# Two load semaphores for the stacked rank operands, and a rearranged tail: order of the last PE sums, residual add of the second half, and the queues of the output stores

A Trainium2 kernel in raw Bass, reviewed for correctness before it was run.

## The reference

~~~python
import numpy as np
import jax
import jax.numpy as jnp
def _softmax(x, axis=-1):
    return jax.nn.softmax(x, axis=axis)
def _gelu(x):
    return jax.nn.gelu(x, approximate=True)
def _silu(x):
    return jax.nn.silu(x)
def _sigmoid(x):
    return jax.nn.sigmoid(x)
def _layernorm(x, axis=-1, eps=1e-05):
    m = jnp.mean(x, axis=axis, keepdims=True)
    v = jnp.var(x, axis=axis, keepdims=True)
    return (x - m) / jnp.sqrt(v + eps)
def _scatter_add(tgt, idx, src, axis=0):
    return tgt.at[idx].add(src)
def _segment_sum(src, seg, n):
    return jax.ops.segment_sum(src, seg, n)
kernel_name = 'mk_cond_resid_d4_seqx_r8_d51918'
def setup_inputs(seed: int=0):
    np.random.seed(seed)
    _w = jnp.asarray
    def _rec_inputs():
        import jax
        import jax.numpy as jnp
        _rk = jax.random.key(seed)
        x = -0.000125 + 0.9999 * jax.random.normal(jax.random.fold_in(_rk, 1), (8, 128, 512), jnp.float32)
        _lenS = 128 - jax.random.randint(jax.random.fold_in(_rk, 7), (8,), 0, max(1, 128 // 4) + 1, jnp.int32)
        _lenS2 = 128 - jax.random.randint(jax.random.fold_in(_rk, 8), (8,), 0, max(1, 128 // 4) + 1, jnp.int32)
        itok_B_0_7 = jax.random.randint(jax.random.fold_in(_rk, 11), (8,), 0, 8, jnp.int32)
        condB_codebook = -0.0625 + 0.715345 * jax.random.normal(jax.random.fold_in(_rk, 12), (8,), jnp.float32)
        itok_B_2_6 = jax.random.randint(jax.random.fold_in(_rk, 13), (8,), 2, 7, jnp.int32)
        itok_B_3_7 = jax.random.randint(jax.random.fold_in(_rk, 14), (8,), 3, 8, jnp.int32)
        return (x, itok_B_0_7, condB_codebook, itok_B_2_6, itok_B_3_7)
    x, itok_B_0_7, condB_codebook, itok_B_2_6, itok_B_3_7 = _rec_inputs()
    def _L0_cond_setup():
        import jax, jax.numpy as jnp
        import numpy as np
        TOP_K = 2
        LANG_BIAS = 5.0
        SCALING = 32.0 / 16.0
        LANGUAGE_PAD_ID = -1
        key = jax.random.key(seed)
        ks = jax.random.split(key, 6)
        B, T, D, O, E, R = (4, 256, 512, 512, 8, 16)
        x = jax.random.normal(ks[0], (B, T, D), dtype=jnp.float32)
        language_ids = jax.random.randint(ks[1], (B,), 0, E).astype(jnp.int64)
        W = jax.random.normal(ks[2], (O, D), dtype=jnp.float32) * (1.0 / np.sqrt(D))
        Wr = jax.random.normal(ks[3], (E, D), dtype=jnp.float32) * (1.0 / np.sqrt(D))
        A = jax.random.normal(ks[4], (E, R, D), dtype=jnp.float32) * (1.0 / np.sqrt(D))
        Bm = jax.random.normal(ks[5], (O, R), dtype=jnp.float32) * 0.0
        Bm = jnp.broadcast_to(Bm, (E, O, R)) + jax.random.normal(ks[5], (E, O, R), dtype=jnp.float32) * 0.02
        return {'x': x, 'language_ids': language_ids, 'W': W, 'Wr': Wr, 'A': A, 'B': Bm}
    _L0_cond_all = _L0_cond_setup()
    _L0_cond_in = {k: v for k, v in _L0_cond_all.items() if k in ('W', 'Wr', 'A', 'B')}
    del _L0_cond_all
    def _L1_cond_setup():
        import jax, jax.numpy as jnp
        import numpy as np
        GROUP = 128
        LORA_ALPHA = 32.0
        LORA_RANK = 64
        key = jax.random.key(seed)
        k1, k2, k3, k4 = jax.random.split(key, 4)
        O, I = (512, 512)
        x = jax.random.normal(k1, (4, 256, I), dtype=jnp.float32)
        weight = jax.random.normal(k2, (O, I), dtype=jnp.float32) * 0.02
        wg = weight.reshape(O, I // GROUP, GROUP)
        scale_log = jnp.log(jnp.clip(jnp.max(jnp.abs(wg), axis=2, keepdims=True), 1e-05))
        codebook = jnp.array([-1.0, -0.25, 0.0, 1.0], dtype=jnp.float32)
        lora_A = jax.random.normal(k3, (LORA_RANK, I), dtype=jnp.float32) * 0.02
        lora_B = jax.random.normal(k4, (O, LORA_RANK), dtype=jnp.float32) * 0.02
        return {'x': x, 'weight': weight, 'scale_log': scale_log, 'codebook': codebook, 'lora_A': lora_A, 'lora_B': lora_B}
    _L1_cond_all = _L1_cond_setup()
    _L1_cond_in = {k: v for k, v in _L1_cond_all.items() if k in ('weight', 'scale_log', 'lora_A', 'lora_B')}
    del _L1_cond_all
    def _L2_cond_setup():
        import jax, jax.numpy as jnp
        import numpy as np
        B, N, H, F = (4, 64, 512, 1376)
        L, R, RANK = (1, 16, 16)
        SCALE = 0.5
        key = jax.random.key(seed)
        ks = jax.random.split(key, 12)
        nrm = lambda k, shape, fan: jax.random.normal(k, shape, jnp.float32) * fan ** (-0.5)
        inp = {'x': jax.random.normal(ks[0], (B, N, H), jnp.float32), 'W_gate': nrm(ks[1], (F, H), H), 'W_up': nrm(ks[2], (F, H), H), 'W_down': nrm(ks[3], (H, F), F), 'A_gate': nrm(ks[4], (L, R, RANK, H), H), 'B_gate': nrm(ks[5], (L, R, F, RANK), RANK), 'A_up': nrm(ks[6], (L, R, RANK, H), H), 'B_up': nrm(ks[7], (L, R, F, RANK), RANK), 'A_down': nrm(ks[8], (L, R, RANK, F), F), 'B_down': nrm(ks[9], (L, R, H, RANK), RANK), 'lora_indices': jax.random.randint(ks[10], (B,), 0, R), 'layer_idx': 0}
        return inp
    _L2_cond_all = _L2_cond_setup()
    _L2_cond_in = {k: v for k, v in _L2_cond_all.items() if k in ('W_gate', 'W_up', 'W_down', 'A_gate', 'B_gate', 'A_up', 'B_up', 'A_down', 'B_down')}
    del _L2_cond_all
    def _L3_cond_setup():
        import jax, jax.numpy as jnp
        import numpy as np
        RANK = 16
        ALPHA = 16.0
        SCALING = ALPHA / RANK
        N_ADAPTERS = 8
        IN_F = 512
        OUT_F = 512
        BATCH = 4
        SEQ = 256
        key = jax.random.key(seed)
        kx, ka, kb, ki = jax.random.split(key, 4)
        x = jax.random.normal(kx, (BATCH, SEQ, IN_F), dtype=jnp.float32)
        A = jax.random.normal(ka, (N_ADAPTERS, OUT_F, RANK), dtype=jnp.float32) * 0.02
        B = jax.random.normal(kb, (N_ADAPTERS, RANK, IN_F), dtype=jnp.float32) * 0.02
        adapter_ids = jax.random.randint(ki, (BATCH,), 0, N_ADAPTERS, dtype=jnp.int32)
        return {'x': x, 'A': A, 'B': B, 'adapter_ids': adapter_ids}
    _L3_cond_all = _L3_cond_setup()
    _L3_cond_in = {k: v for k, v in _L3_cond_all.items() if k in ('A', 'B')}
    del _L3_cond_all
    return {'x': x, 'itok_B_0_7': itok_B_0_7, 'condB_codebook': condB_codebook, 'itok_B_2_6': itok_B_2_6, 'itok_B_3_7': itok_B_3_7, 'L0_cond_W': _L0_cond_in['W'], 'L0_cond_Wr': _L0_cond_in['Wr'], 'L0_cond_A': _L0_cond_in['A'], 'L0_cond_B': _L0_cond_in['B'], 'L1_cond_weight': _L1_cond_in['weight'], 'L1_cond_scale_log': _L1_cond_in['scale_log'], 'L1_cond_lora_A': _L1_cond_in['lora_A'], 'L1_cond_lora_B': _L1_cond_in['lora_B'], 'L2_cond_W_gate': _L2_cond_in['W_gate'], 'L2_cond_W_up': _L2_cond_in['W_up'], 'L2_cond_W_down': _L2_cond_in['W_down'], 'L2_cond_A_gate': _L2_cond_in['A_gate'], 'L2_cond_B_gate': _L2_cond_in['B_gate'], 'L2_cond_A_up': _L2_cond_in['A_up'], 'L2_cond_B_up': _L2_cond_in['B_up'], 'L2_cond_A_down': _L2_cond_in['A_down'], 'L2_cond_B_down': _L2_cond_in['B_down'], 'L3_cond_A': _L3_cond_in['A'], 'L3_cond_B': _L3_cond_in['B']}
def reference(x, itok_B_0_7, condB_codebook, itok_B_2_6, itok_B_3_7, L0_cond_W, L0_cond_Wr, L0_cond_A, L0_cond_B, L1_cond_weight, L1_cond_scale_log, L1_cond_lora_A, L1_cond_lora_B, L2_cond_W_gate, L2_cond_W_up, L2_cond_W_down, L2_cond_A_gate, L2_cond_B_gate, L2_cond_A_up, L2_cond_B_up, L2_cond_A_down, L2_cond_B_down, L3_cond_A, L3_cond_B):
    import jax
    import jax.numpy as jnp
    def _L0_cond_ref(x, language_ids, W, Wr, A, B):
        import jax, jax.numpy as jnp
        import numpy as np
        TOP_K = 2
        LANG_BIAS = 5.0
        SCALING = 32.0 / 16.0
        LANGUAGE_PAD_ID = -1
        base = jnp.einsum('btd,od->bto', x, W)
        E = Wr.shape[0]
        logits = jnp.einsum('btd,ed->bte', x.astype(jnp.float32), Wr.astype(jnp.float32))
        expert_targets = language_ids
        valid = expert_targets >= 0
        tgt = jnp.where(valid, expert_targets, 0)
        bias = jax.nn.one_hot(tgt, E, dtype=logits.dtype) * LANG_BIAS
        bias = jnp.where(valid[:, None], bias, 0.0)
        logits = logits + bias[:, None, :]
        topw, topi = jax.lax.top_k(logits, TOP_K)
        weights = jax.nn.softmax(topw, axis=-1)
        gates = jnp.sum(jax.nn.one_hot(topi, E, dtype=weights.dtype) * weights[..., None], axis=-2)
        gates = gates.astype(x.dtype)
        h = jnp.einsum('btd,erd->bter', x, A)
        lora_out = jnp.einsum('bter,bte,eor->bto', h, gates, B)
        return base + SCALING * lora_out
    def _L1_cond_ref(x, weight, scale_log, codebook, lora_A, lora_B):
        import jax, jax.numpy as jnp
        import numpy as np
        GROUP = 128
        LORA_ALPHA = 32.0
        LORA_RANK = 64
        O, I = weight.shape
        lora_delta = lora_B @ lora_A * (LORA_ALPHA / LORA_RANK)
        cb = codebook / jnp.clip(jnp.max(jnp.abs(codebook)), 1e-08)
        scale = jnp.exp(scale_log)
        wg = (weight + lora_delta).reshape(O, I // GROUP, GROUP)
        normalized = wg / scale
        thresholds = (cb[:-1] + cb[1:]) * 0.5
        idx = jnp.searchsorted(thresholds, normalized, side='left')
        quantized = cb[idx]
        w = jax.lax.stop_gradient(quantized - normalized) + normalized
        w_q = (w * scale).reshape(O, I)
        w_eff = w_q + lora_delta
        return x @ w_eff.T
    def _L2_cond_ref(x, W_gate, W_up, W_down, A_gate, B_gate, A_up, B_up, A_down, B_down, lora_indices, layer_idx):
        import jax, jax.numpy as jnp
        import numpy as np
        B, N, H, F = (4, 64, 512, 1376)
        L, R, RANK = (1, 16, 16)
        SCALE = 0.5
        def lora_add(base, inp, A, B):
            Ab = A[layer_idx][lora_indices]
            Bb = B[layer_idx][lora_indices]
            t = jnp.einsum('bri,bni->bnr', Ab, inp)
            return base + jnp.einsum('bor,bnr->bno', Bb, t) * SCALE
        gate = lora_add(jnp.einsum('bnh,fh->bnf', x, W_gate), x, A_gate, B_gate)
        up = lora_add(jnp.einsum('bnh,fh->bnf', x, W_up), x, A_up, B_up)
        act = jax.nn.silu(gate) * up
        down = lora_add(jnp.einsum('bnf,hf->bnh', act, W_down), act, A_down, B_down)
        return down
    def _L3_cond_ref(x, A, B, adapter_ids):
        import jax, jax.numpy as jnp
        import numpy as np
        RANK = 16
        ALPHA = 16.0
        SCALING = ALPHA / RANK
        N_ADAPTERS = 8
        IN_F = 512
        OUT_F = 512
        BATCH = 4
        SEQ = 256
        B_sel = B[adapter_ids]
        A_sel = A[adapter_ids]
        Bx = jnp.einsum('bni,bri->bnr', x, B_sel)
        out = jnp.einsum('bnr,bor->bno', Bx, A_sel)
        return out * SCALING
    x = x + _L0_cond_ref(x, itok_B_0_7, L0_cond_W, L0_cond_Wr, L0_cond_A, L0_cond_B)
    x = x + _L1_cond_ref(x, L1_cond_weight, L1_cond_scale_log, condB_codebook, L1_cond_lora_A, L1_cond_lora_B)
    x = x + _L2_cond_ref(x, L2_cond_W_gate, L2_cond_W_up, L2_cond_W_down, L2_cond_A_gate, L2_cond_B_gate, L2_cond_A_up, L2_cond_B_up, L2_cond_A_down, L2_cond_B_down, itok_B_2_6, 0)
    x = x + _L3_cond_ref(x, L3_cond_A, L3_cond_B, itok_B_3_7)
    return x
_drawn_inputs = setup_inputs
def setup_inputs(seed=0):
    import zlib
    import numpy as np
    out = dict(_drawn_inputs(seed))
    spreads = {}
    factors = {'L0_cond_Wr': 4.213}
    for name, (base, spread) in spreads.items():
        noise = np.random.default_rng([zlib.crc32(name.encode()), seed]).standard_normal(out[name].shape)
        drawn = base * np.exp(spread * noise) if base else spread * noise
        out[name] = jnp.asarray(drawn.astype(out[name].dtype))
    for name, factor in factors.items():
        out[name] = (out[name] * factor).astype(out[name].dtype)
    return out
~~~

## The kernel before

This version passed the check below.

Parts that the change does not touch are left out, as marked.

~~~python
from contextlib import ExitStack
import concourse.bass as bass
from concourse import mybir
ALU = mybir.AluOpType
ACT = mybir.ActivationFunctionType
AX_X = mybir.AxisListType.X
F32 = mybir.dt.float32
F32R = mybir.dt.float32r
BF16 = mybir.dt.bfloat16
I32 = mybir.dt.int32
P = 128
D = 512
KC = D // P
NB = 8
BT = 128
TOK = NB * BT
H = TOK // 2
HB = NB // 2
E = 8
R = 16
R1 = 64
NCB = 8
F = 1376
NJ = -(-F // P)
FP = NJ * P
AW = E * R + E
G4 = 4
STACKED = 2 * G4 * R
UP_PARTS = 16 * 12
GATE, UP, TDOWN, SPARE, DOWN = 0, 1, 2, 3, 4
def program(nc, t):
    with ExitStack() as ctx:
        cursor = [-(-nc.sbuf_base // 64) * 64]
        def sb(name, shape, dt=F32, at=None):
            n = 4
            for s in shape[1:]:
                n *= s
            off = cursor[0] if at is None else at
            if at is None:
                cursor[0] += -(-n // 64) * 64
            return nc.alloc_sbuf_tensor_at(name, list(shape), dt, offset=off)
        def sem(name):
            return ctx.enter_context(nc.semaphore(name))
        ps = ctx.enter_context(nc.psum_tensor("ps", [P, 8, 512], F32))
        y = sb("y", [P, KC, TOK])
        y_hi = sb("y_hi", [P, KC, TOK], F32R)
        y_lo = sb("y_lo", [P, KC, TOK], F32R)
        aw = sb("aw", [P, KC, AW])
        consts = sb("consts", [P, P + 2 * H + 2 * E + 2])
# ... lines 50 to 91 left out
        KB = 1024
# ... lines 93 to 97 left out
        ad = sb("ad", [P, 2, HB, G4, R], F32R, at=region + 28 * KB)
        dn_hi = sb("dn_hi", [P, KC, H], F32R, at=region)
        dn_lo = sb("dn_lo", [P, KC, H], F32R, at=region + 8 * KB)
        act_hi = sb("act_hi", [P, 2, H], F32R, at=region2 + 16 * KB)
        act_lo = sb("act_lo", [P, 2, H], F32R, at=region2 + 20 * KB)
# ... lines 103 to 117 left out
        bd = sb("bd", [P, 4, D], F32R)
        a3r = sb("a3r", [P, 2, D])
        a3 = sb("a3", [P, 4, D], F32R)
        b3r = sb("b3r", [P, NB, KC, R])
        b_part = sb("b_part", [P, D])
        b3 = sb("b3", [P, KC, NB, G4, R], F32R, at=early)
        idx = sb("idx", [1, 2 * NB], I32)
        ident_r = sb("ident_r", [P, P], F32R)
        idle = sb("idle", [P, 512], BF16)
        assert cursor[0] <= nc.sbuf_usable_end
        ld_aw, ld_l1, ld_c, ld_masks, ld_cb, ld_slog, ld_lang, ld_w1, ld_w0, ld_b0, ld_idx = (
            sem(n) for n in ("ld_aw", "ld_l1", "ld_c", "ld_masks", "ld_cb", "ld_slog", "ld_lang", "ld_w1", "ld_w0", "ld_b0", "ld_idx"))
        ld_x = [sem("ld_x0"), sem("ld_x1")]
        ld_ag, ld_ad, ld_b3 = sem("ld_ag"), sem("ld_ad"), sem("ld_b3")
        ld_bd, ld_a3 = sem("ld_bd"), sem("ld_a3")
        ld_wgu = [sem("ld_wgu0"), sem("ld_wgu1")]
        ld_wd = [sem("ld_wd0"), sem("ld_wd1")]
        ld_bl = [sem("ld_bl0"), sem("ld_bl1")]
        ld_t, st_out = sem("ld_t"), sem("st_out")
        s_delta, s_hlog, s_l0, s_ght, s_w1t, s_l1 = (
            sem(n) for n in ("s_delta", "s_hlog", "s_l0", "s_ght", "s_w1t", "s_l1"))
        s_ta, s_g, s_u, s_d, s_td, s_dn, s_t3, s_o3 = (
            sem(n) for n in ("s_ta", "s_g", "s_u", "s_d", "s_td", "s_dn", "s_t3", "s_o3"))
        a_dc, a_es, a_exp, a_yh, a_w0, a_b0, a_gh, a_w1t = (
            sem(n) for n in ("a_dc", "a_es", "a_exp", "a_yh", "a_w0", "a_b0", "a_gh", "a_w1t"))
        a_th, a_silu, a_ah, a_wg, a_wd, a_bl = (sem(n) for n in ("a_th", "a_silu", "a_ah", "a_wg", "a_wd", "a_bl"))
        v_chain, v_rs, v_cb, v_dm, v_gate, v_y, v_yl, v_w0, v_gh, v_q, v_w1t = (
            sem(n) for n in ("v_chain", "v_rs", "v_cb", "v_dm", "v_gate", "v_y", "v_yl", "v_w0",
                             "v_gh", "v_q", "v_w1t"))
        v_step, a_step, p_yl, p_b0, v_w, v_idle, a_l1, v_l1, a_ident, a_dn, v_dn, a_out = (sem(n) for n in ("v_step", "a_step", "p_yl", "p_b0", "v_w", "v_idle", "a_l1", "v_l1",
                                                      "a_ident", "a_dn", "v_dn", "a_out"))
        v_tm, v_tl, v_act, v_al, v_wg, v_wd, v_ad, v_bl, v_out = (
            sem(n) for n in ("v_tm", "v_tl", "v_act", "v_al", "v_wg", "v_wd", "v_ad", "v_bl", "v_out"))
        p_chain, p_n, p_w, p_ag, p_ad, p_bd, p_a3, p_b3 = (
            sem(n) for n in ("p_chain", "p_n", "p_w", "p_ag", "p_ad", "p_bd", "p_a3", "p_b3"))
        def by_group(v, o):
            return v[:, KC * o:KC * (o + 1)].unsqueeze(2).to_broadcast([P, KC, P])
        def groups(v):
            return v.rearrange("p (g n) -> p g n", g=KC)
        def half(h):
            return slice(h * H, (h + 1) * H)
        y_lo_by = {0: (v_yl, KC), 1: (p_yl, KC), 2: (p_yl, 2 * KC), 3: (p_yl, 3 * KC)}
# ... lines 160 to 166 left out
        def _(sp):
# ... lines 168 to 170 left out
            def load_x(h):
                for c in range(0, KC, 2):
                    sp.dma_start(y[:, c:c + 2, half(h)], xv[:, c:c + 2, half(h)]).then_inc(ld_x[h], 16)
            sp.dma_start(lora1[:], t["lora1"].rearrange("r (u n) -> r u n", u=2)).then_inc(ld_l1, 16)
            sp.dma_start(cbk[:], t["cb"].partition_broadcast(P)).then_inc(ld_cb, 16)
# ... lines 176 to 217 left out
            def load_wgu(j, q, s, h):
                if not (isinstance(q, int) and q == 0):
                    sp.wait_ge(a_wg, 2 * q + s - 1)
                    sp.wait_ge(v_wg, 2 * q + s - 1)
                    sp.wait_ge(v_bl, 2 * q + s - 1)
                sp.dma_start(wgu[:, s], t["wgu"][bass.ds(j, 1)].rearrange("j p n -> (j p) n")).then_inc(ld_wgu[s], 16)
                for b in range(HB):
                    src = t["bgu"][bass.ds(bl_idx[HB * h + b], 1), bass.ds(j, 1)].rearrange("a j r n -> (a j r) n")
                    sp.dma_start(grouped(blr[:, s, b // 2].rearrange("p u f -> p (u f)"), b % 2),
                                 repeated(src)).then_inc(ld_bl[s], 16)
            def load_wd(j, q, s):
                if not (isinstance(q, int) and q == 0):
                    sp.wait_ge(a_wd, 2 * q + s - 1)
                    sp.wait_ge(v_wd, 2 * q + s - 1)
                sp.dma_start(wd[:, s], t["wd"][bass.ds(j, 1)].rearrange("j p n -> (j p) n")).then_inc(ld_wd[s], 16)
            def stack_up(h):
                sp.wait_ge(a_th, h + 1)
                sp.wait_ge(v_tl, h + 1)
                for u, dst in enumerate((tg, tu)):
                    for b in range(2):
                        to, row = b * G4 * R, (u * 2 + b) * 2 * R
                        for src, rows, at_ in ((t_hi, 2 * R, 0), (t_hi, R, 2 * R), (t_lo, R, 3 * R)):
                            sp.dma_start(dst[to + at_:to + at_ + rows, h].bitcast(F32),
                                            src[row:row + rows].bitcast(F32)).then_inc(ld_t, 16)
            bl_idx = {b: adapter2(b) for b in range(HB)}
            load_wgu(0, 0, 0, 0)
            load_wgu(1, 0, 1, 0)
            for b in range(NB):
                load_a(b)
            load_wd(0, 0, 0)
            for b in range(NB):
                load_ad(b)
            load_bd_a3(0)
            for b in range(NB):
                load_b3(b)
            for h in range(2):
                n0 = NJ * h
                if h == 1:
                    load_wd(0, n0 // 2, n0 % 2)
                if h == 1:
                    load_wgu(2, (n0 + 2) // 2, n0 % 2, h)
                for j in (1, 2):
                    n = n0 + j
                    load_wd(j, n // 2, n % 2)
                    if h == 0:
                        stack_up(j - 1)
                    if h == 0 and j == 1:
                        load_wgu(2, (n0 + 2) // 2, n0 % 2, h)
                    load_wgu(j + 2, (n + 2) // 2, n % 2, h)
                if h == 1:
                    load_bd_a3(1)
                with sp.Fori(0, 3) as i:
                    for k in range(2):
                        n = n0 + 3 + k
                        load_wd(3 + k + 2 * i, n // 2 + i, n % 2)
                        load_wgu(5 + k + 2 * i, (n + 2) // 2 + i, n % 2, h)
                if h == 0:
                    bl_idx.update({b: adapter2(b) for b in range(HB, NB)})
                for j in (9, 10):
                    n = n0 + j
                    load_wd(j, n // 2, n % 2)
                    if h == 0:
                        load_wgu(j - 9, (n + 2) // 2, n % 2, 1)
            ov = t["out"].rearrange("(c p) n -> p c n", p=P)
            for h in range(2):
                for c in range(KC):
                    if h == 1 and c % 2 == 0:
                        sp.wait_ge(a_out, c // 2 + 1)
                    else:
                        sp.wait_ge(v_out, c + 1 if h == 0 else KC + c // 2 + 1)
                    sp.dma_start(ov[:, c, half(h)], y[:, c, half(h)]).then_inc(st_out, 16)
            sp.wait_ge(st_out, 16 * 2 * KC)
        @block.tensor
        def _(pe):
            def three(out, w_hi, w_lo, r_hi, r_lo, start, stop):
                nc.tensor.matmul(out, w_hi, r_hi, start=start, stop=False, skip_group_check=True)
                nc.tensor.matmul(out, w_hi, r_lo, start=False, stop=False, skip_group_check=True)
                return nc.tensor.matmul(out, w_lo, r_hi, start=False, stop=stop, skip_group_check=True)
            def y_ready(group):
                pe.wait_ge(a_yh, KC * (group + 1))
                pe.wait_ge(*y_lo_by[group])
            def keep_warm(bank, n):
                for _ in range(n):
                    nc.tensor.matmul(ps[:, bank], idle[:, 0:P], idle[:], start=True, stop=True)
            pe.wait_ge(v_idle, 1)
            keep_warm(7, 13)
            pe.wait_ge(a_l1, 1)
            pe.wait_ge(v_l1, 1)
            for o in range(KC):
                three(ps[:, o], lora1_hi[:, 0, o * P:(o + 1) * P], lora1_lo[:, 0, o * P:(o + 1) * P],
                      lora1_hi[:, 1], lora1_lo[:, 1], True, True).then_inc(s_delta, 1)
            def router(h):
                pe.wait_ge(ld_x[h], 32)
# ... lines 311 to 319 left out
            def l0_base(h, o):
                for c in range(KC):
                    if h == 0 and o == 0:
                        pe.wait_ge(a_w0, c + 1)
                        pe.wait_ge(v_w0, c + 1)
                    three(ps[:, 4 * h + o], w0_hi[:, c, o * P:(o + 1) * P], w0_lo[:, c, o * P:(o + 1) * P],
                          y_hi[:, c, half(h)], y_lo[:, c, half(h)], c == 0, False)
            def l0_lora(h):
                pe.wait_ge(a_b0, 1)
# ... lines 329 to 331 left out
                for o in range(KC):
                    three(ps[:, 4 * h + o], b0_hi[:, o * P:(o + 1) * P], b0_lo[:, o * P:(o + 1) * P],
                          gh_hi[:, half(h)], gh_lo[:, half(h)], False, True).then_inc(s_l0, 1)
            y_ready(0)
            pe.wait_ge(a_dc, KC)
# ... lines 337 to 364 left out
            def l1(h, o):
                pe.wait_ge(a_w1t, o + 1)
                pe.wait_ge(v_w1t, o + 1)
                for c in range(KC):
                    last = three(ps[:, 4 * h + o], w1t_hi[:, o, c], w1t_lo[:, o, c],
                                 y_hi[:, c, half(h)], y_lo[:, c, half(h)], c == 0, c == KC - 1)
                last.then_inc(s_l1, 1)
            def t_up(h):
# ... lines 373 to 376 left out
                for c in range(KC):
                    for part, y_part in enumerate((y_hi, y_lo)):
                        if part == 0:
                            pe.wait_ge(a_yh, KC * (4 + h) + c + 1)
                        else:
                            pe.wait_ge(lo_by, lo_count - KC + c + 1)
                        for p in range(2):
                            w = ag[:, 2 * h + p, c].rearrange("p u b s r -> p (u b s r)")
                            cols = slice(h * H + p * 2 * BT, h * H + (p + 1) * 2 * BT)
                            last = nc.tensor.matmul(ps[:, SPARE, p * 2 * BT:(p + 1) * 2 * BT], w, y_part[:, c, cols],
                                                    start=(c == 0 and part == 0 and p == 0), stop=(c == KC - 1 and part == 1),
                                                    skip_group_check=True)
                last.then_inc(s_ta, 1)
            y_ready(2)
            l1(0, 0)
            l1(0, 1)
            w1_transpose(2)
            w1_transpose(3)
            l1(0, 2)
            l1(0, 3)
            y_ready(3)
            l1(1, 0)
            t_up(0)
            l1(1, 1)
            l1(1, 2)
            l1(1, 3)
            def gate_or_up(which, bank, s, h, done):
                for c in range(KC):
                    three(ps[:, bank], wgu_hi[:, s, which, c], wgu_lo[:, s, which, c],
                          y_hi[:, c, half(h)], y_lo[:, c, half(h)], c == 0, False)
                pe.wait_ge(ld_t, UP_PARTS * (h + 1))
                tt = tg if which == 0 else tu
                for p in range(2):
                    last = nc.tensor.matmul(ps[:, bank, p * 2 * BT:(p + 1) * 2 * BT], bl[:, s, p, which],
                                            tt[:, h, p * 2 * BT:(p + 1) * 2 * BT], start=False, stop=(p == 1),
                                            skip_group_check=True)
                last.then_inc(done, 1)
            def gate(q, s, h, first=False):
                n = 2 * q + s
                pe.wait_ge(a_wg, n + 1)
                pe.wait_ge(v_wg, n + 1)
                pe.wait_ge(v_bl, n + 1)
                if not first:
                    pe.wait_ge(a_silu, n)
                gate_or_up(0, GATE, s, h, s_g)
            def up(q, s, h, first=False):
                if not first:
                    pe.wait_ge(v_act, 2 * q + s)
                gate_or_up(1, UP, s, h, s_u)
            def t_down(q, s, first):
# ... lines 427 to 431 left out
                for p in range(2):
                    cols = slice(p * 2 * BT, (p + 1) * 2 * BT)
                    out = ps[:, TDOWN, cols]
                    w = ad[:, s, 2 * p:2 * p + 2].rearrange("p b g r -> p (b g r)")
                    nc.tensor.matmul(out, w, act_hi[:, s, cols], start=(first and p == 0), stop=False,
                                     skip_group_check=True)
                    last = nc.tensor.matmul(out, w, act_lo[:, s, cols], start=False, stop=False,
                                            skip_group_check=True)
                return last
            def down(q, s, first=False):
                n = 2 * q + s
                pe.wait_ge(a_wd, n + 1)
                pe.wait_ge(v_wd, n + 1)
                for o in range(KC):
                    last = three(ps[:, DOWN + o], wd_hi[:, s, o * P:(o + 1) * P], wd_lo[:, s, o * P:(o + 1) * P],
                                 act_hi[:, s], act_lo[:, s], first, False)
                last.then_inc(s_d, 1)
            def down_lora(h):
                pe.wait_ge(p_bd, 2 * (h + 1))
                pe.wait_ge(v_tl, 3 + 2 * h)
                for o in range(KC):
                    for p in range(2):
                        cols = slice(p * 2 * BT, (p + 1) * 2 * BT)
                        last = nc.tensor.matmul(ps[:, DOWN + o, cols], bd[:, 2 * h + p, o * P:(o + 1) * P], td[:, cols],
                                                start=False, stop=(p == 1), skip_group_check=True)
                    last.then_inc(s_dn, 1)
            def b3_product(h, c, hi, lo, start, stop):
                for part, v in enumerate((hi, lo)):
                    for p in range(2):
                        w = b3[:, c, HB * h + 2 * p:HB * h + 2 * p + 2].rearrange("p b g r -> p (b g r)")
                        last = nc.tensor.matmul(ps[:, SPARE, p * 2 * BT:(p + 1) * 2 * BT], w,
                                                v[:, p * 2 * BT:(p + 1) * 2 * BT],
                                                start=(start and part == 0 and p == 0), stop=(stop and part == 1),
                                                skip_group_check=True)
                return last
            def t_three(h):
                pe.wait_ge(p_b3, h + 1)
                y_ready(6)
                for c in range(KC):
                    last = b3_product(h, c, y_hi[:, c, half(h)], y_lo[:, c, half(h)], c == 0, c == KC - 1)
                last.then_inc(s_t3, 1)
            def last_results():
                banks = (GATE, UP, TDOWN, DOWN)
                def add(o, hi, lo, start):
                    nc.tensor.matmul(ps[:, banks[o]], ident_r[:], hi, start=start, stop=False, skip_group_check=True)
                    nc.tensor.matmul(ps[:, banks[o]], ident_r[:], lo, start=False, stop=False, skip_group_check=True)
                pe.wait_ge(p_b3, 2)
                pe.wait_ge(v_out, KC)
                for c in range(KC):
                    b3_product(1, c, y_hi[:, c, half(1)], y_lo[:, c, half(1)], c == 0, False)
                pe.wait_ge(a_ident, 1)
                for o in range(3):
                    add(o, y_hi[:, o, half(1)], y_lo[:, o, half(1)], True)
                for c in range(KC):
                    pe.wait_ge(a_dn, c + 1)
                    pe.wait_ge(v_dn, c + 1)
                    last = b3_product(1, c, dn_hi[:, c], dn_lo[:, c], False, c == KC - 1)
                last.then_inc(s_t3, 1)
                add(3, y_hi[:, 3, half(1)], y_lo[:, 3, half(1)], True)
                for o in range(KC):
                    add(o, dn_hi[:, o], dn_lo[:, o], False)
                for o in range(KC):
                    out_three(1, o, banks[o])
            def out_three(h, o, bank):
                if h == 0 and o > 0:
                    pe.wait_ge(v_out, o)
                pe.wait_ge(p_a3, 2 * (h + 1))
                pe.wait_ge(v_tl, 4 + 2 * h)
                for p in range(2):
                    cols = slice(p * 2 * BT, (p + 1) * 2 * BT)
                    last = nc.tensor.matmul(ps[:, bank, cols], a3[:, 2 * h + p, o * P:(o + 1) * P], td[:, cols],
                                            start=(h == 0 and p == 0), stop=True, skip_group_check=True)
                last.then_inc(s_o3, 1)
            for h in range(2):
                n0 = NJ * h
                def at(j):
                    return (n0 + j) // 2, (n0 + j) % 2
                y_ready(4 + h)
                gate(*at(0), h, first=(h == 0))
# ... lines 511 to 518 left out
                if h == 1:
                    t_three(0)
                pe.wait_ge(v_y, KC * (4 if h == 0 else 5))
                if h == 1:
                    pe.wait_ge(v_tm, 3)
                t_down(*at(0), True)
                down(*at(0), first=True)
                gate(*at(2), h)
                if h == 1:
# ... lines 528 to 530 left out
                if h == 1:
                    out_three(0, 1, SPARE)
                t_down(*at(1), False)
                down(*at(1))
                if h == 1:
# ... lines 536 to 544 left out
                if h == 1:
                    out_three(0, 3, SPARE)
                t_down(*at(NJ - 1), False).then_inc(s_td, 1)
                down(*at(NJ - 1))
            down_lora(1)
            last_results()
        @block.scalar
        def _(act_e):
            def cast(out, in_):
                return nc.scalar.activation(out, in_, ACT.Copy)
            def split_y(h, c):
                return cast(y_hi[:, c, half(h)], y[:, c, half(h)]).then_inc(a_yh, 1)
            def result_hi(layer, h):
                if layer < 2:
# ... lines 559 to 591 left out
            for h in range(2):
                act_e.wait_ge(s_ght, h + 1)
                cast(gh_hi[:, half(h)], ps[:, 4 + h]).then_inc(a_gh, 1)
                quant_add(quant_order[10 + 2 * h:12 + 2 * h])
            result_hi(0, 0)
# ... lines 597 to 607 left out
            def split_wgu(q, s):
                n = 2 * q + s
                if not (isinstance(q, int) and q == 0):
                    act_e.wait_ge(s_u, n - 1)
                act_e.wait_ge(ld_wgu[s], 16 * (q + 1))
# ... lines 613 to 617 left out
            def split_wd(q, s):
                n = 2 * q + s
                if not (isinstance(q, int) and q == 0):
                    act_e.wait_ge(s_d, n - 1)
                act_e.wait_ge(ld_wd[s], 16 * (q + 1))
# ... lines 623 to 627 left out
            def silu(q, s):
                n = 2 * q + s
                act_e.wait_ge(s_g, n + 1)
                if not (isinstance(q, int) and q == 0):
                    act_e.wait_ge(v_act, n - 1)
                nc.scalar.activation(silu_g[:, s], ps[:, GATE], ACT.Silu).then_inc(a_silu, 1)
            def act_split(q, s):
                n = 2 * q + s
                act_e.wait_ge(v_act, n + 1)
                if not (isinstance(q, int) and q == 0):
                    act_e.wait_ge(s_d, n - 1)
                cast(act_hi[:, s], act[:, s]).then_inc(a_ah, 1)
            def ranks_hi(k):
                act_e.wait_ge(v_tm, k)
                cast(t_hi[:], tm[:]).then_inc(a_th, 1)
            ranks_hi(1)
            cast(ident_r[:], ident).then_inc(a_ident, 1)
            split_wgu(0, 1)
            result_hi(1, 1)
            for h in range(2):
                n0 = NJ * h
                def at(j):
                    return (n0 + j) // 2, (n0 + j) % 2
                split_wd(*at(0))
                silu(*at(0))
                if h == 1:
                    result_hi(2, 0)
                act_split(*at(0))
                if h == 0:
                    act_e.wait_ge(ld_t, UP_PARTS)
                    ranks_hi(2)
                split_wgu(*at(2))
                split_wd(*at(1))
                silu(*at(1))
                act_split(*at(1))
                if h == 1:
                    ranks_hi(4)
                split_wgu(*at(3))
                silu(*at(2))
                split_wd(*at(2))
                act_split(*at(2))
                split_wgu(*at(4))
                with act_e.Fori(0, 3) as i:
                    for k in range(2):
                        q, s = at(3 + k)
                        split_wd(q + i, s)
                        silu(q + i, s)
                        act_split(q + i, s)
                        split_wgu(q + i + 1, s)
                for j in (9, 10):
                    split_wd(*at(j))
                    silu(*at(j))
                    act_split(*at(j))
                    if h == 0:
                        split_wgu(*at(j + 2))
                if h == 0:
                    act_e.wait_ge(ld_t, 2 * UP_PARTS)
                ranks_hi(3 + 2 * h)
            for c in range(KC):
                act_e.wait_ge(s_dn, KC + c + 1)
                cast(dn_hi[:, c], ps[:, DOWN + c]).then_inc(a_dn, 1)
            ranks_hi(6)
            for o, bank in ((0, GATE), (2, TDOWN)):
                act_e.wait_ge(s_o3, KC + o + 1)
                cast(y[:, o, half(1)], ps[:, bank]).then_inc(a_out, 1)
        @block.vector
        def _(dve):
            count = [0]
            def link(ins):
                count[0] += 1
                ins.then_inc(v_chain, 1)
                dve.wait_ge(v_chain, count[0])
            TT, TS = nc.vector.tensor_tensor, nc.vector.tensor_scalar
            def lo_of(out, whole, hi):
                return TT(out, whole, hi.bitcast(F32), ALU.subtract)
            def y_lo_of(group, h, c):
                dve.wait_ge(a_yh, KC * group + c + 1)
                lo_of(y_lo[:, c, half(h)], y[:, c, half(h)], y_hi[:, c, half(h)]).then_inc(v_yl, 1)
            nc.vector.memset(idle[:], 0.0).then_inc(v_idle, 1)
            dve.wait_ge(a_l1, 1)
            lo_of(lora1_lo[:], lora1[:], lora1_hi[:]).then_inc(v_l1, 1)
            dve.wait_ge(ld_cb, 16)
            link(TS(c_abs, cbk[:], -1.0, None, ALU.mult))
            link(TT(c_abs, c_abs, cbk[:], ALU.max))
            link(nc.vector.tensor_reduce(cbt[:, 5, 0:1], c_abs, AX_X, ALU.max))
            link(TS(cbt[:, 5, 0:1], cbt[:, 5, 0:1], 1e-8, None, ALU.max))
            link(nc.vector.reciprocal(cbt[:, 5, 1:2], cbt[:, 5, 0:1]))
            link(TS(c_n, cbk[:], cbt[:, 5, 1:2], None, ALU.mult))
            TT(step[:, 0:7], c_n[:, 1:8], c_n[:, 0:7], ALU.subtract)
            link(TT(thr[:, 0:7], c_n[:, 1:8], c_n[:, 0:7], ALU.add))
            link(TS(thr[:, 0:7], thr[:, 0:7], 0.5, None, ALU.mult))
            link(nc.vector.tensor_copy(u[:, 3:4], thr[:, 3:4]))
            TT(u[:, 1:2], thr[:, 1:2], thr[:, 3:4], ALU.min)
            link(TT(u[:, 5:6], thr[:, 5:6], thr[:, 3:4], ALU.max))
# ... lines 722 to 727 left out
            dve.wait_ge(a_es, 1)
            nc.vector.reciprocal(rscale[:], scale[:]).then_inc(v_rs, 1)
            def router_bias():
                dve.wait_ge(ld_lang, 16)
                link(nc.vector.tensor_copy(lang_f[:], lang_i[:]))
                dve.wait_ge(ld_c, 16)
                link(TT(bias[:], lang_f[:].unsqueeze(2).to_broadcast([P, NB, E]),
                        e_iota.unsqueeze(1).to_broadcast([P, NB, E]), ALU.is_equal))
                link(TS(bias[:], bias[:], 5.0, None, ALU.mult))
            def router_top2():
# ... lines 738 to 741 left out
                link(TT(lg.rearrange("p (k b) e -> p k b e", b=2), bias[:].rearrange("p (k b) e -> p k b e", b=2),
                        hl[:, :, :, E * R:AW], ALU.add))
                link(nc.vector.tensor_reduce(m1, lg, AX_X, ALU.max))
                for src, m, oh in ((lg, m1, oh1), (lg2, m2, oh2)):
# ... lines 746 to 785 left out
            def gh_split(h):
                dve.wait_ge(a_gh, h + 1)
                lo_of(gh_lo[:, half(h)], ps[:, 4 + h], gh_hi[:, half(h)]).then_inc(v_gh, 1)
            router_bias()
            for c in range(KC):
# ... lines 791 to 820 left out
            quant_product(6, 3)
            def add_result(done, h, c, bank):
                dve.wait_ge(done, KC * h + c + 1)
                return TT(y[:, c, half(h)], y[:, c, half(h)], ps[:, bank], ALU.add)
# ... lines 825 to 842 left out
            link(TT(groups(w1q[:, 2]), groups(w1q[:, 2]), by_group(scale, 2), ALU.mult))
            TT(w1q[:, 2], w1q[:, 2], delta[:, 2], ALU.add).then_inc(v_w, 1)
            add_result(s_l0, 1, 0, 4).then_inc(v_y, 1)
            add_result(s_l0, 1, 1, 5).then_inc(v_y, 1)
# ... lines 847 to 850 left out
            def split_wgu(q, s):
# ... lines 852 to 856 left out
                nc.vector.scalar_tensor_tensor(whole, whole.bitcast(F32), minus_b_lo,
                                               blr[:, s].rearrange("p a u f -> p (a u f)"),
                                               ALU.mult, ALU.add).then_inc(v_bl, 1)
            def split_wd(q, s):
                dve.wait_ge(a_wd, 2 * q + s + 1)
# ... lines 862 to 865 left out
            def act_up(q, s):
                n = 2 * q + s
                dve.wait_ge(s_u, n + 1)
                dve.wait_ge(a_silu, n + 1)
                if not (isinstance(q, int) and q == 0):
                    dve.wait_ge(a_ah, n - 1)
                    dve.wait_ge(v_al, n - 1)
# ... lines 873 to 877 left out
            def ranks_up(h):
# ... lines 879 to 881 left out
                lo_of(t_lo[:], tm[:], t_hi[:]).then_inc(v_tl, 1)
            def ranks_stacked(k, done, count_, bank, factor):
                dve.wait_ge(done, count_)
                nc.vector.scalar_tensor_tensor(tm[:], ps[:, bank], factor, pair_mask, ALU.mult, ALU.mult).then_inc(v_tm, 1)
                dve.wait_ge(a_th, k)
                nc.vector.scalar_tensor_tensor(td[:], t_hi[:].bitcast(F32), minus_t_lo, tm[:],
                                               ALU.mult, ALU.add).then_inc(v_tl, 1)
            for c in range(KC):
                add_result(s_l1, 0, c, c).then_inc(v_y, 1)
# ... lines 891 to 900 left out
            for c in range(KC):
                y_lo_of(5, 1, c)
            def out_result(h, c, bank):
                add_result(s_o3, h, c, bank).then_inc(v_out, 1)
            for h in range(2):
                n0 = NJ * h
                def at(j):
                    return (n0 + j) // 2, (n0 + j) % 2
                split_wd(*at(0))
                split_ad(*at(0), 0, h)
                if h == 1:
                    for c in range(KC):
                        add_result(s_dn, 0, c, DOWN + c).then_inc(v_y, 1)
                act_up(*at(0))
                if h == 1:
                    for c in range(KC):
                        y_lo_of(6, 0, c)
                act_split(*at(0))
                if h == 0:
                    dve.wait_ge(ld_t, UP_PARTS)
                    ranks_up(1)
                split_wgu(*at(2))
                split_wd(*at(1))
                split_ad(*at(1), 1, h)
                act_up(*at(1))
                act_split(*at(1))
                if h == 1:
                    ranks_stacked(4, s_t3, 1, SPARE, 2.0)
                split_wgu(*at(3))
                split_wd(*at(2))
                split_ad(*at(2), 2, h)
                if h == 1:
                    out_result(0, 0, SPARE)
                act_up(*at(2))
                if h == 1:
                    out_result(0, 1, SPARE)
                act_split(*at(2))
                if h == 1:
# ... lines 939 to 946 left out
                        act_split(q + i, s)
                        split_wgu(q + i + 1, s)
                for j in (9, 10):
                    split_wd(*at(j))
                    split_ad(*at(j), j, h)
                    act_up(*at(j))
                    act_split(*at(j))
                    if h == 0:
                        split_wgu(*at(j + 2))
                if h == 1:
                    out_result(0, 3, SPARE)
                ranks_stacked(3 + 2 * h, s_td, h + 1, TDOWN, 1.0)
            for c in range(KC):
                dve.wait_ge(a_dn, c + 1)
                lo_of(dn_lo[:, c], ps[:, DOWN + c], dn_hi[:, c]).then_inc(v_dn, 1)
            ranks_stacked(6, s_t3, 2, SPARE, 2.0)
            for o, bank in ((1, UP), (3, DOWN)):
                dve.wait_ge(s_o3, KC + o + 1)
                nc.vector.tensor_copy(y[:, o, half(1)], ps[:, bank]).then_inc(v_out, 1)
        @block.gpsimd
        def _(pool):
            count = [0]
            def link(ins):
                count[0] += 1
                ins.then_inc(p_chain, 1)
                pool.wait_ge(p_chain, count[0])
            TT, copy = nc.gpsimd.tensor_tensor, nc.gpsimd.tensor_copy
            pool.wait_ge(ld_w1, 32)
            for o in (0, 2, 3):
                pool.wait_ge(a_dc, o + 1)
                link(TT(w1n[:, o], w1[:, o], delta[:, o], ALU.add))
                if o == 0:
                    pool.wait_ge(v_rs, 1)
                TT(groups(w1n[:, o]), groups(w1n[:, o]), by_group(rscale, o), ALU.mult).then_inc(p_n, 1)
            def y_lo_of(version, h, c):
                pool.wait_ge(a_yh, KC * version + c + 1)
                TT(y_lo[:, c, half(h)], y[:, c, half(h)], y_hi[:, c, half(h)].bitcast(F32),
                   ALU.subtract).then_inc(p_yl, 1)
            def y_lo_half(version, h):
# ... lines 986 to 991 left out
            for o in (0, 1, 3):
                if o == 3:
                    y_lo_half(2, 0)
                pool.wait_ge(v_q, min(o, 2) + 1)
                link(TT(w1q[:, o], w1q[:, o], w1n[:, o], ALU.add))
                link(TT(groups(w1q[:, o]), groups(w1q[:, o]), by_group(scale, o), ALU.mult))
                TT(w1q[:, o], w1q[:, o], delta[:, o], ALU.add).then_inc(p_w, 1)
            def split(pairs, done):
                for hi, lo, raw in pairs:
# ... lines 1001 to 1017 left out
            def stack_b(h, p, dst, raw, ld, done):
# ... lines 1019 to 1021 left out
                link(nc.gpsimd.tensor_scalar(b_part[:], out.bitcast(F32), minus_b_lo, None, ALU.mult))
                TT(out, raw[:, p], b_part[:], ALU.add).then_inc(done, 1)
                pool.wait_ge(done, 2 * h + p + 1)
            def split_ad(q, s, j, h):
# ... lines 1026 to 1064 left out
def kernel(**inputs):
# ... lines 1066 to 1110 left out
    for name, v in arrays.items():
        v = np.ascontiguousarray(v)
        feeds[name + "_dram"] = v
        aps[name] = nc.dram_tensor(name + "_dram", v.shape, mb.dt.from_np(v.dtype), kind="ExternalInput").ap()
    aps["out"] = nc.dram_tensor("out_dram", (D, TOK), mb.dt.float32, kind="ExternalOutput").ap()
# ... lines 1116 to 1119 left out
~~~

## The change

The stacked low-rank operands `tg` and `tu` get a semaphore each, so the gate product can start once its six pieces have landed, without waiting for the six of the up product. In the tail, the products that feed the last rank projection go first on the tensor engine. The residual of chunks 1 and 3 in the second half moves from identity matmuls to a VectorE add at evacuation. ScalarE stores the two chunks it evacuates from its own DMA queue, and SP stores the rest.

~~~diff
--- before.py
+++ after.py
@@ -25,9 +25,9 @@
 FP = NJ * P
 AW = E * R + E
 G4 = 4
 STACKED = 2 * G4 * R
-UP_PARTS = 16 * 12
+STACK_PARTS = 16 * 6
 GATE, UP, TDOWN, SPARE, DOWN = 0, 1, 2, 3, 4
 def program(nc, t):
     with ExitStack() as ctx:
         cursor = [-(-nc.sbuf_base // 64) * 64]
@@ -132,9 +132,9 @@
         ld_bd, ld_a3 = sem("ld_bd"), sem("ld_a3")
         ld_wgu = [sem("ld_wgu0"), sem("ld_wgu1")]
         ld_wd = [sem("ld_wd0"), sem("ld_wd1")]
         ld_bl = [sem("ld_bl0"), sem("ld_bl1")]
-        ld_t, st_out = sem("ld_t"), sem("st_out")
+        ld_t, st_out = [sem("ld_tg"), sem("ld_tu")], sem("st_out")
         s_delta, s_hlog, s_l0, s_ght, s_w1t, s_l1 = (
             sem(n) for n in ("s_delta", "s_hlog", "s_l0", "s_ght", "s_w1t", "s_l1"))
         s_ta, s_g, s_u, s_d, s_td, s_dn, s_t3, s_o3 = (
             sem(n) for n in ("s_ta", "s_g", "s_u", "s_d", "s_td", "s_dn", "s_t3", "s_o3"))
@@ -237,9 +237,9 @@
                     for b in range(2):
                         to, row = b * G4 * R, (u * 2 + b) * 2 * R
                         for src, rows, at_ in ((t_hi, 2 * R, 0), (t_hi, R, 2 * R), (t_lo, R, 3 * R)):
                             sp.dma_start(dst[to + at_:to + at_ + rows, h].bitcast(F32),
-                                            src[row:row + rows].bitcast(F32)).then_inc(ld_t, 16)
+                                            src[row:row + rows].bitcast(F32)).then_inc(ld_t[u], 16)
             bl_idx = {b: adapter2(b) for b in range(HB)}
             load_wgu(0, 0, 0, 0)
             load_wgu(1, 0, 1, 0)
             for b in range(NB):
@@ -279,13 +279,10 @@
                     if h == 0:
                         load_wgu(j - 9, (n + 2) // 2, n % 2, 1)
             ov = t["out"].rearrange("(c p) n -> p c n", p=P)
             for h in range(2):
-                for c in range(KC):
-                    if h == 1 and c % 2 == 0:
-                        sp.wait_ge(a_out, c // 2 + 1)
-                    else:
-                        sp.wait_ge(v_out, c + 1 if h == 0 else KC + c // 2 + 1)
+                for c in (range(KC) if h == 0 else (1, 3)):
+                    sp.wait_ge(v_out, c + 1 if h == 0 else KC + c // 2 + 1)
                     sp.dma_start(ov[:, c, half(h)], y[:, c, half(h)]).then_inc(st_out, 16)
             sp.wait_ge(st_out, 16 * 2 * KC)
         @block.tensor
         def _(pe):
@@ -403,9 +400,9 @@
             def gate_or_up(which, bank, s, h, done):
                 for c in range(KC):
                     three(ps[:, bank], wgu_hi[:, s, which, c], wgu_lo[:, s, which, c],
                           y_hi[:, c, half(h)], y_lo[:, c, half(h)], c == 0, False)
-                pe.wait_ge(ld_t, UP_PARTS * (h + 1))
+                pe.wait_ge(ld_t[which], STACK_PARTS * (h + 1))
                 tt = tg if which == 0 else tu
                 for p in range(2):
                     last = nc.tensor.matmul(ps[:, bank, p * 2 * BT:(p + 1) * 2 * BT], bl[:, s, p, which],
                                             tt[:, h, p * 2 * BT:(p + 1) * 2 * BT], start=False, stop=(p == 1),
@@ -478,19 +475,18 @@
                 pe.wait_ge(p_b3, 2)
                 pe.wait_ge(v_out, KC)
                 for c in range(KC):
                     b3_product(1, c, y_hi[:, c, half(1)], y_lo[:, c, half(1)], c == 0, False)
-                pe.wait_ge(a_ident, 1)
-                for o in range(3):
-                    add(o, y_hi[:, o, half(1)], y_lo[:, o, half(1)], True)
                 for c in range(KC):
                     pe.wait_ge(a_dn, c + 1)
                     pe.wait_ge(v_dn, c + 1)
                     last = b3_product(1, c, dn_hi[:, c], dn_lo[:, c], False, c == KC - 1)
                 last.then_inc(s_t3, 1)
-                add(3, y_hi[:, 3, half(1)], y_lo[:, 3, half(1)], True)
+                pe.wait_ge(a_ident, 1)
                 for o in range(KC):
-                    add(o, dn_hi[:, o], dn_lo[:, o], False)
+                    if o % 2 == 0:
+                        add(o, y_hi[:, o, half(1)], y_lo[:, o, half(1)], True)
+                    add(o, dn_hi[:, o], dn_lo[:, o], o % 2 == 1)
                 for o in range(KC):
                     out_three(1, o, banks[o])
             def out_three(h, o, bank):
                 if h == 0 and o > 0:
@@ -653,9 +649,10 @@
                 if h == 1:
                     result_hi(2, 0)
                 act_split(*at(0))
                 if h == 0:
-                    act_e.wait_ge(ld_t, UP_PARTS)
+                    act_e.wait_ge(ld_t[0], STACK_PARTS)
+                    act_e.wait_ge(ld_t[1], STACK_PARTS)
                     ranks_hi(2)
                 split_wgu(*at(2))
                 split_wd(*at(1))
                 silu(*at(1))
@@ -680,17 +677,21 @@
                     act_split(*at(j))
                     if h == 0:
                         split_wgu(*at(j + 2))
                 if h == 0:
-                    act_e.wait_ge(ld_t, 2 * UP_PARTS)
+                    act_e.wait_ge(ld_t[0], 2 * STACK_PARTS)
+                    act_e.wait_ge(ld_t[1], 2 * STACK_PARTS)
                 ranks_hi(3 + 2 * h)
             for c in range(KC):
                 act_e.wait_ge(s_dn, KC + c + 1)
                 cast(dn_hi[:, c], ps[:, DOWN + c]).then_inc(a_dn, 1)
             ranks_hi(6)
             for o, bank in ((0, GATE), (2, TDOWN)):
                 act_e.wait_ge(s_o3, KC + o + 1)
                 cast(y[:, o, half(1)], ps[:, bank]).then_inc(a_out, 1)
+                act_e.wait_ge(a_out, o // 2 + 1)
+                act_e.dma_start(t["out"].rearrange("(c p) n -> p c n", p=P)[:, o, half(1)],
+                                y[:, o, half(1)]).then_inc(st_out, 16)
         @block.vector
         def _(dve):
             count = [0]
             def link(ins):
@@ -916,9 +917,10 @@
                     for c in range(KC):
                         y_lo_of(6, 0, c)
                 act_split(*at(0))
                 if h == 0:
-                    dve.wait_ge(ld_t, UP_PARTS)
+                    dve.wait_ge(ld_t[0], STACK_PARTS)
+                    dve.wait_ge(ld_t[1], STACK_PARTS)
                     ranks_up(1)
                 split_wgu(*at(2))
                 split_wd(*at(1))
                 split_ad(*at(1), 1, h)
@@ -961,9 +963,9 @@
                 lo_of(dn_lo[:, c], ps[:, DOWN + c], dn_hi[:, c]).then_inc(v_dn, 1)
             ranks_stacked(6, s_t3, 2, SPARE, 2.0)
             for o, bank in ((1, UP), (3, DOWN)):
                 dve.wait_ge(s_o3, KC + o + 1)
-                nc.vector.tensor_copy(y[:, o, half(1)], ps[:, bank]).then_inc(v_out, 1)
+                TT(y[:, o, half(1)], y[:, o, half(1)], ps[:, bank], ALU.add).then_inc(v_out, 1)
         @block.gpsimd
         def _(pool):
             count = [0]
             def link(ins):
~~~

## The check

The check is the build for the chip, then a run in the instruction-level simulator with its race detector on. The run must end, and the outputs must be finite and agree with the reference within bounds. The ways it can end:

A. it passes
B. a data race: two accesses to the same memory (SBUF, PSUM or DRAM) that nothing orders, a PSUM bank conflict among them
C. a semaphore race: a wait that different increments can meet, or an increment or clear that is not ordered with a wait and can change what the wait sees
D. deadlock or hang: instructions wait on each other for ever, whether the build finds the cycle, the simulator stops, or the run times out
E. NaN or inf turns up in an output or on the way
F. wrong values: finite, but they differ from the reference by more than the check allows
G. a read of memory that was never written or still holds another tile's data, or an access out of bounds
H. the build refuses the kernel: no space, an operand or instruction that the hardware rules do not allow, or a check of the builder such as low-precision accumulation
I. the chip stops the program with an error

## The review, before the run

**`ld_t` split.** `stack_up(h)` issues 2 (b) x 3 pieces per `u`, so each semaphore gains 6 x 16 = 96 = `STACK_PARTS` per half. Index 0 is `tg`, and `gate_or_up` picks `tg` for `which == 0` and waits on `ld_t[which]`. The operand and its semaphore match.

Waits are 96 for h = 0 and 192 for h = 1. Increments from `stack_up(1)` could meet the 96 early only if they overlapped `stack_up(0)`. SP first waits for `a_th` and `v_tl` at 2. Those come from `ranks_hi(2)` and `ranks_up(1)`, and ACT and DVE wait for 96 on both semaphores before them. The groups cannot mix.

Overwriting `t_hi` and `t_lo` while DMAs read them is covered by the same double waits. `ranks_hi(3)` is preceded by 192 on both. `t_lo` is not written again after `ranks_up(1)`.

**Ordering lost on PE.** The first gate now passes with only the `tg` pieces landed. SP issues any piece only after `a_th` and `v_tl`, so the first six still imply that DVE has read SPARE into `tm`. A later `t_up(1)` into SPARE keeps that edge. `tu` is read only in `up`, behind `ld_t[1]`.

**PSUM groups in `last_results`.**
- GATE (0) and TDOWN (2) start with `y_hi`, then take `y_lo`, `dn_hi` and `dn_lo`.
- UP (1) and DOWN (4) start on `dn_hi`, because `o % 2 == 1` is passed as `start`, and that matmul covers all 512 columns.
- `out_three(1, ...)` has `start` False and accumulates in every bank.
- DOWN still held the down result of chunk 0. PE has waited for `a_dn` and `v_dn` at 4, so both readers are done.
- TDOWN was read before `v_tl` 5, which `down_lora(1)` waits for.
- GATE and UP were last read before `act_hi` was made, and the down products consume that.
- SPARE is finished at `s_t3` before DVE reads it. The later PE writes go to other banks.

**Residual, second half.** Even chunks get `y_hi + y_lo + dn + three` from PE and are copied out. Odd chunks get `dn + three` from PE plus fp32 `y` through `TT(y, y, ps, ALU.add)`. Each term is counted once.

`y[:, o, half(1)]` must still hold the layer-1 value. `y_lo_of(5, 1, c)` subtracts from that same memory, and layer 2 of this half goes to `dn_hi` and `dn_lo` instead of `y`. DVE's `a_yh` wait there orders ACT's earlier read and DVE's own earlier write. The instruction takes one SBUF and one PSUM input, as `add_result` does. The fp32 add is at least as accurate as the hi/lo route.

**Evacuation counts.** `s_o3` has 4 from half 0, so chunk o of half 1 is `KC + o + 1`. DVE raises `v_out` to 5 for chunk 1 and 6 for chunk 3. SP waits `KC + c // 2 + 1`, which is 5 and 6 for c = 1 and 3.

ACT raises `a_out` to 1 and 2 and waits `o // 2 + 1`, which is 1 and 2, before each `dma_start`. The store is therefore ordered after the write, even on its own engine. ACT is a permitted HWDGE issuer.

**`st_out`.** There are 4 + 2 stores from SP and 2 from ACT, so 8 x 16 = 128 = `16 * 2 * KC`. Two queues now feed one semaphore, but the only wait asks for the full total, which no subset can reach. The DRAM slices are disjoint.

**Deadlock.** PE waits for `dn` before the identity adds. `dn` depends only on `s_dn`, which is raised earlier in PE order. `a_ident` is raised early by ACT. No cycle appears.

**Space.** One semaphore more, about 95 in all. No new SBUF.

**Least trust.** Two things rest on omitted lines. A remaining use of `UP_PARTS` or of `ld_t` as a scalar would fail at build, and an overlay on `y` would spoil its late read. The visible waits on PE, ACT and DVE are all converted, and `y` comes from the plain cursor. The shared `st_out` comes next, closed by the total wait.

Chances: A 92, B 2, C 2, D 1, E 0, F 1, G 0.5, H 1.5, I 0.

Forecast: A

## The result

The version passed the check.

## Why

The run shows that the version passes. No try with a part left out is shown, so the slips named below are reasoned from the code and were not run.

**The split of `ld_t`.** In `stack_up(h)` each `u` has two values of `b` with three pieces each, so each semaphore gains 6 × 16 = 96 per half, which is `STACK_PARTS`. `u` 0 writes `tg` and raises `ld_t[0]`. The gate calls `gate_or_up(0, ...)`, reads `tg` and waits on `ld_t[which]`.

The pieces for the second half cannot help the first wait. SP first passes `sp.wait_ge(a_th, h + 1)` and `sp.wait_ge(v_tl, h + 1)` with h = 1. The second `a_th` and the second `v_tl` come from `ranks_hi(2)` on ScalarE and `ranks_up(1)` on VectorE. Each of these stands after waits for 96 on both semaphores.

The same double waits protect the sources `t_hi` and `t_lo`. Before `ranks_hi(3)` ScalarE waits for 192 on both. Had it waited there only on `ld_t[0]`, that wait alone would not have kept it from overwriting `t_hi` while the `tu` pieces of the second half were still reading it.

**PSUM banks in the tail.** Every moved start in `last_results` comes later in PE order than before, or opens the same bank after the same waits. The odd chunks now open on `dn_hi`, since `add(o, dn_hi[:, o], dn_lo[:, o], o % 2 == 1)` passes the start flag there. It covers all 512 columns and replaces the old up product in UP and the old down result in DOWN. A constant False would have added those leftovers.

DOWN is still the source of `dn_hi` and `dn_lo` for chunk 0. PE has already passed `a_dn` and `v_dn` at 4 in the preceding loop. The write to DOWN therefore follows both reads.

**The residual.** Chunks 0 and 2 get it on PE, from `y_hi` and `y_lo`, and ScalarE only casts the bank out. Chunks 1 and 3 get it from `TT(y[:, o, half(1)], y[:, o, half(1)], ps[:, bank], ALU.add)`. Keeping `tensor_copy` would have lost it, and keeping the identity products as well would have doubled it.

The add needs the layer-1 value in `y`. In the second half the layer-2 result goes to `dn_hi` and `dn_lo`, and no visible line writes it to `y`. `y_lo_of(5, 1, c)` waits for `a_yh`, so ScalarE's read of the same bytes is also over.

**The stores.** On ScalarE the cast raises `a_out`, and `act_e.wait_ge(a_out, o // 2 + 1)` waits for 1 and then 2 before each `dma_start`. SP waits for `v_out` 5 and 6 for chunks 1 and 3; the first four increments belong to the first half. SP issues 4 + 2 stores and ScalarE 2, so `st_out` reaches 128 = `16 * 2 * KC`. Two queues share that semaphore, but the only wait asks for the full total. SP still waiting for eight of its own stores is not required; without ScalarE's two increments the wait would never end.

**Not settled.** The lines left out include the layer-1 add of the second half and the waits at the head of `t_down`. The pass speaks for them only as a whole. Neither time nor error size is shown, so nothing tells whether the new order is faster or how much accuracy changes.

## On a chip

No run on a chip is shown, so the time gained and the precision of the float32r products there stay open. The shared `st_out` should hold on a chip too: the Trainium skill's page "DMA: Bandwidth & Descriptors" says that only the full count shows that the data has landed, and the code waits for the full 128.

## The review in hindsight

The forecast was right. The deciding step was to check the moves with numbers: 96 per semaphore and half, the start flag of each of the four banks, and 5 and 6 on `v_out` beside 1 and 2 on `a_out`. The sum "each term is counted once" closed the likeliest source of wrong values.

The section "Ordering lost on PE" asked a useful question, namely what the old wait for all twelve pieces had implied beyond the data itself, and answered it from the waits at the head of `stack_up`.

Two places are thinner than they could be. The deadlock paragraph treats only the tail. It does not say why the doubled waits on ScalarE and VectorE end: SP issues the pieces of both groups in one loop, with no wait between them. For GATE and UP the review argues through `act_hi`, which leans on waits in lines left out. The shorter argument is that the version before, which passed, opened the banks GATE, UP and TDOWN earlier in PE order than this one does.

## What to carry to other kernels

When one semaphore is split in two, recount the increments per group. Then look at every waiter that used the old total as leave to overwrite a source, since it now needs both groups to have landed, by its own waits or by an order that implies them. When a residual moves from the matrix engine to the evacuating engine, check for each bank that exactly one of them adds it and that the first remaining matmul carries the start flag. When stores move to another queue, recount the final total; if stores in flight that nothing orders share a semaphore, on one queue or on several, only the full count may be waited for.
